# A change to a kernel

A Trainium2 kernel in raw Bass. Each change is traced through the code before it is run; then its result is given, and at the end why.

## The inputs

From the reference program:

~~~python
kernel_name = 'mk_seq_preln_d2_jaxref_r8_88e21c'
~~~

The reference program's inputs, by name, type and shape:

~~~text
L0_attn_x: float32 [16, 256, 128]
L0_attn_W1: float32 [128, 128]
L0_attn_b1: float32 [128]
L0_attn_W2: float32 [128, 16]
L0_attn_b2: float32 [16]
L0_attn_W3: float32 [128, 16]
L0_attn_b3: float32 [16]
L0_attn_A: float32 [128, 16]
L0_ffn_Wr: float32 [128, 9]
L0_ffn_Wg: float32 [9, 128, 352]
L0_ffn_Wu: float32 [9, 128, 352]
L0_ffn_Wd: float32 [9, 352, 128]
L1_attn_Wk: float32 [128, 128]
L1_attn_Wq: float32 [128, 128]
L1_attn_Wv: float32 [128, 128]
L1_attn_Wu: float32 [128, 128]
L1_attn_kln_w: float32 [8]
L1_attn_kln_b: float32 [8]
L1_attn_qln_w: float32 [8]
L1_attn_qln_b: float32 [8]
L1_ffn_centroids: float32 [64, 128]
L1_ffn_expert_biases: float32 [64]
L1_ffn_Ws_up: float32 [128, 64]
L1_ffn_Ws_down: float32 [64, 128]
L1_ffn_W_up: float32 [64, 128, 64]
L1_ffn_W_down: float32 [64, 64, 128]
~~~

## The kernel

This version passes the check below. Parts that the changes do not touch are left out, as marked.

~~~python
from contextlib import ExitStack
import concourse.bass as bass
from concourse import mybir
F32 = mybir.dt.float32
F32R = mybir.dt.float32r
BF16 = mybir.dt.bfloat16
I32 = mybir.dt.int32
ALU = mybir.AluOpType
ACT = mybir.ActivationFunctionType
AX = mybir.AxisListType
ds = bass.ds
P = 128
LN_EPS = 1e-5
BIG = 1.0e30
def apart(eng, passed):
    eng.sem_inc(passed, 1)
class Tickets:
    def __init__(self, eng, sem, base=0):
        self.eng, self.sem, self.base, self.n = eng, sem, base, 0
    def done(self, ins):
        ins.then_inc(self.sem, 1)
        self.n += 1
        return self.n
    def need(self, ticket):
        self.eng.wait_ge(self.sem, self.base + ticket)
    def link(self, ins):
        self.need(self.done(ins))
def bass_two_layers(nc, x, W1, b1, W2, b2, W3, b3, Wr, Wg, Wu, Wd, WkT, WqT, WvT, WuT, kln_w, kln_b, qln_w, qln_b,
                    cent, ebias, Ws_up, Ws_down, W_up, W_down, out):
    B, L, D = x.shape
    T = B * L
    NT = T // P
# ... lines 33 to 38 left out
    SUB = 4
# ... lines 40 to 48 left out
    with ExitStack() as ctx:
        def sb(name, shape, dt):
            return ctx.enter_context(nc.sbuf_tensor(name, shape, dt))
# ... lines 52 to 54 left out
        bank = [ps[:, i, :] for i in range(8)]
        x_res = sb("x_res", [P, NT, D], F32)
        ident = sb("ident", [P, P], F32)
        eps_c = sb("eps_c", [P, 1], F32)
# ... lines 59 to 61 left out
        mv = sb("mv", [P, 2, SUB, 2], F32)
        lnv = sb("lnv", [P, 2, SUB], F32)
        rstd = sb("rstd", [P, 2, SUB], F32)
# ... lines 65 to 82 left out
        bias = sb1("bias", [P, 2, M1], F32)
# ... lines 84 to 106 left out
        base = sb1("base", [P, E1], F32)
# ... lines 108 to 139 left out
        E2, F2 = cent.shape[1], W_up.shape[2]
# ... lines 141 to 148 left out
        wst = sb("wst", [P, 2, WC], F32)
        shf = sb("shf", [P, F2 + D], F32)
        shh = sb("shh", [P, F2 + D], F32R)
        shl = sb("shl", [P, F2 + D], F32R)
        cen_s = sb("cen_s", [P, E2], F32)
        ebi = sb("ebi", [P, E2], F32)
        attn = ExitStack()
        def sb2(name, shape, dt):
            return attn.enter_context(nc.sbuf_tensor(name, shape, dt))
        H = 16
        S = D // H
        HW = 32
        KA, QA = 2, 2
        KS = 3 * S
# ... lines 163 to 176 stand in the diff
        crs = sb2("crs", [P, 2], F32)
        xc = sb2("xc", [P, 2, D], F32)
        xch = sb2("xch", [P, 2, P], F32R)
        xcl = sb2("xcl", [P, 2, P], F32R)
        zs = sb2("zs", [P, 2, 2, 3 * D], F32)
        ms = sb2("ms", [P, 2 * H], F32)
        csq = sb2("csq", [P, 2, 2 * D], F32)
        vsm = sb2("vsm", [P, 2, 2 * H], F32)
# ... lines 185 to 197 stand in the diff
        ot = sb2("ot", [P, 2, 4, 2 * P], F32)
        rc = sb2("rc", [P, 2, H], F32)
        oo = sb2("oo", [P, 2, D], F32)
        ooT = sb2("ooT", [P, 2, P], F32)
        attn.close()
# ... lines 203 to 209 stand in the diff
        bi = sb("bi", [P, SUB, E2], F32)
        m8 = sb("m8", [P, SUB, 8], F32)
        mr = sb("mr", [P, SUB, E2], F32)
        g4 = sb("g4", [P, 6, SUB, E2], F32)
# ... lines 214 to 219 stand in the diff
        hl4 = sb("hl4", [P, 3, TT], F32R)
        oT4 = sb("oT4", [P, TT], F32)
        y4 = sb("y4", [P, 2, SUB, D], F32)
        NU = NP2 + 1
        x_in = [sem(f"x_in{i}") for i in range(4)]
# ... lines 225 to 229 left out
        dve_passed, pool_passed = sem("dve_passed"), sem("pool_passed")
# ... lines 231 to 249 left out
        wd_done, sh_in, sh_done, d_const = (sem(n) for n in (
            "w2_parts", "shared_in", "shared_parts", "d_const"))
        act_d, dve_d = sem("act_d"), sem("dve_d")
        dve_s = sem("dve_s")
        d_mv, d_rs, d_xn, d_T, d_Tc, d_hl, d_af, d_afc, d_ex, d_cs, d_cT, d_cw = (sem(n) for n in (
            "ln4_stats", "ln4_rstd", "ln4_out", "ln4_T", "ln4_T_copied", "x4_parts", "r2_logits", "r2_copied", "r2_exp",
            "r2_weights", "r2_T", "r2_done"))
        u_up, u_cw, u_sg, u_h, u_hh, u_hl, u_dn, u_oT, u_y, u_T = (sem(n) for n in (
# ... lines 258 to 261 left out
        c_mv, c_rs, c_xn, c_xT, c_xh, c_xl, c_z, c_zs, c_cen, c_sq, c_vs, c_rq, c_n, c_wb, c_nh, c_lo, c_dup, c_vp = (
# ... lines 263 to 265 left out
        c_T, c_qT, c_kT, c_S1, c_mx, c_nm, c_T2, c_q2, c_S2, c_P, c_PV, c_OT, c_F1, c_F2, c_F3, c_F4, c_F5, c_F6 = (
# ... lines 267 to 270 left out
        QU = E1 * I1 // (NPIECE // 2 - 1)
        QC = E1 * JC // (NPIECE // 2 - 1)
# ... lines 273 to 277 left out
        DVE_S, DVE_D = 4, 19
# ... lines 279 to 289 left out
        def tiles_of(eng, tile):
            last = T // TT - 1
            tile(0, 0, None, True, True)
            tile(1, 1, (0, 0, 0), True, True)
            with eng.Fori(1, (last - 1) // 2) as it:
                tile(it * 2, 0, (it * 2 - 1, 1, it - 1), True, True)
# ... lines 296 to 301 stand in the diff
            if u % 2:
                eng.wait_ge(u_hlp, t * (NU // 2) + u // 2 + 1)
            else:
                eng.wait_ge(u_hl, t * (NU - NU // 2) + u // 2 + 1)
        def rows(h, n):
            return slice((h % 4) * HW, (h % 4) * HW + n)
# ... lines 308 to 311 left out
        def heads4(v, c):
            return v[:, :, c * D:(c + 1) * D].rearrange("p u (h s) -> p u h s", h=H)
        def over_both(w, c):
            return w[:, c, :, :].rearrange("p h s -> p (h s)").unsqueeze(1).broadcast_to([P, 2, D])
# ... lines 316 to 320 left out
        def _(sp_):
            for i in range(4):
                n = NT // 4
                sp_.dma_start(x_res[:, i * n:(i + 1) * n, :], x_tok[:, i * n:(i + 1) * n, :]).then_inc(x_in[i], 16)
            for o, src in ((0, W1), (D, W2), (D + N, W3)):
                sp_.dma_start(w123[:, o:o + src.shape[1]], src).then_inc(small_in, 16)
            for r in range(2):
                for o, src in ((0, b1), (D, b2), (D + N, b3)):
                    n = src.shape[0]
                    sp_.dma_start(bias[:, r, o:o + n],
                                  src.rearrange("(a n) -> a n", a=1).broadcast_to([P, n])).then_inc(small_in, 16)
# ... lines 332 to 338 left out
            def load_block(b, u):
                src = sp_.value_load(blk_src[0:1, ds(b, 1)], min_val=0, max_val=(E1 - 1) * REG + T)
                sp_.dma_start(xb[:, u, :], xs[ds(src, P), :]).then_inc(xb_in[u], 16)
            for u in range(4):
                sp_.sem_inc(ys_out[u], 16)
            def store_block(b, u):
                sp_.wait_ge(yb_r, b + 1)
                sp_.dma_start(ys[ds(b * P, P), :], yb[:, u, :]).then_inc(ys_out[u], 16)
            sp_.wait_ge(tails, 1)
            for e in range(E1):
                first_row = sp_.value_load(tail[0:1, e:e + 1], min_val=0, max_val=(E1 - 1) * REG + T)
                sp_.dma_start(xs[ds(first_row, P), :], zrow[:, :]).then_inc(tails_in, 16)
# ... lines 351 to 373 left out
            sp_.dma_start(wuT[:, :], WuT).then_inc(c_in, 16)
            for j, w in enumerate((qln_w, kln_w, qln_b, kln_b)):
                sp_.dma_start(ln8[:, j, :], w.rearrange("(a n) -> a n", a=1).broadcast_to([P, S])).then_inc(c_in, 16)
            sp_.dma_start(shf[:, 0:F2], Ws_up).then_inc(sh_in, 16)
            sp_.dma_start(shf[0:F2, F2:F2 + D], Ws_down).then_inc(sh_in, 16)
            sp_.dma_start(cen_s[:, :], cent).then_inc(sh_in, 16)
# ... lines 380 to 400 left out
        def _(pool):
# ... lines 402 to 414 left out
            own.done(pool.affine_select(out=ident[:, :], in_=ident[:, :], compare_op=ALU.not_equal, fill=1.0,
                                        base=0, pattern=[[-1, P]], channel_multiplier=1))
            own.done(pool.affine_select(out=trif[:, :], in_=trif[:, :], compare_op=ALU.is_gt, fill=0.0,
                                        base=0, pattern=[[1, P]], channel_multiplier=-1))
# ... lines 419 to 438 left out
            def gather(b, p):
# ... lines 440 to 442 left out
                pool.tensor_copy(gps[:, p, :], gpi[:, ds(b * (2 * K1), 2 * K1)]).then_inc(gps_r, 1)
# ... lines 444 to 459 left out
            own.done(pool.affine_select(out=identb[:, :], in_=identb[:, :], compare_op=ALU.not_equal, fill=1.0,
                                        base=0, pattern=[[-1, P]], channel_multiplier=1))
            own.done(pool.affine_select(out=mskf[:, 0, :], in_=mskf[:, 0, :], compare_op=ALU.is_ge, fill=-BIG,
                                        base=0, pattern=[[-1, P]], channel_multiplier=1))
            own.done(pool.affine_select(out=mskf[:, 1, :], in_=mskf[:, 1, :], compare_op=ALU.is_ge, fill=-BIG,
                                        base=0, pattern=[[1, P]], channel_multiplier=-1))
# ... lines 466 to 468 left out
            def p1_pool(b, p):
                pool.wait_ge(c_rq, b + 1)
                for n, c in ((1, 1), (2, 0)):
                    cols = slice(c * D, (c + 1) * D)
                    pool.tensor_tensor(heads4(nq[:, 0, :, :], c), heads4(zs[:, p, :, :], c),
                                       rq[:, :, c * H:(c + 1) * H].unsqueeze(3).broadcast_to([P, 2, H, S]),
                                       op=ALU.mult).then_inc(c_n, 1)
                    pool.wait_ge(c_n, b * 2 + n)
                    pool.tensor_tensor(nq[:, 1, :, cols], nq[:, 0, :, cols], over_both(lnw, c), op=ALU.mult).then_inc(pool_w, 1)
                    pool.wait_ge(pool_w, b * 2 + n)
                    pool.tensor_tensor(nq[:, 0, :, cols], nq[:, 1, :, cols], over_both(lnb, c), op=ALU.add).then_inc(c_wb, 1)
            def p1_low(b, p):
# ... lines 481 to 484 left out
                for n, dst, c, o in ((1, ks, 1, S), (2, qs, 0, 2 * S)):
                    pool.wait_ge(c_nh, b * 2 + n)
                    apart(pool, pool_passed)
                    pool.tensor_tensor(dst[:, p, :, :, o:o + S], heads4(nq[:, 0, :, :], c),
                                       dst[:, p, :, :, 0:S].bitcast(F32), op=ALU.subtract).then_inc(c_lo, 1)
            def p2_pool(b, p):
                if not isinstance(b, int) or b >= 2:
                    pool.wait_ge(c_PV, (b - 1) * 4)
                    apart(pool, pool_passed)
                pool.tensor_copy(vp[:, p, :, :, 0:S],
                                 zs[:, p, :, 2 * D:3 * D].rearrange("p u (h s) -> p u h s", h=H)).then_inc(c_vp, 1)
            def parts(c, p, loads):
                pool.wait_ge(w_in[p], loads)
                apart(pool, pool_passed)
                pool.tensor_copy(wh[:, ds(c * WC, WC)], wst[:, p, :]).then_inc(pool_h, 1)
                pool.wait_ge(pool_h, c + 1)
# ... lines 501 to 506 stand in the diff
                if A:
                    gather(i + 4, p)
                if isinstance(i, int) and i == -2:
                    for zeros in (qs[:, :, :, :, :], kz[:, 0, :, :, :], kz[:, 1, :, :, :]):
                        pool.memset(zeros.bitcast(F32), 0.0).then_inc(c_const, 1)
                if M:
                    p2_pool(i + 1, 1 - p)
                if E:
                    parts(i, p, (half + 1) * (16 * WC // D))
# ... lines 516 to 536 stand in the diff
                    apart(pool, pool_passed)
                    pool.tensor_tensor(hl4[:, u % 3, :], h4[:, u % 3, :], hh4[:, u % 3, :].bitcast(F32),
                                       op=ALU.subtract).then_inc(u_hlp, 1)
            tiles_of(pool, pool_tile)
        @block.scalar
        def _(act):
# ... lines 543 to 545 left out
            def rstd_of(own, bufs, ready, stats, n):
                m, l, r = bufs
                act.wait_ge(stats, n + 1)
                own.link(act.activation(l[:, :], m[:, :, 1], ACT.Ln, bias=eps_c[:, 0:1]))
                act.activation(r[:, :], l[:, :], ACT.Exp, scale=-0.5).then_inc(ready, 1)
            def copy_T(dst, first_bank, ready, made, n, s):
                act.wait_ge(made, 2 * n + s + 1)
                act.activation(dst[:, s, :, :].rearrange("p k d -> p (k d)"), bank[first_bank + s][:, :],
                               ACT.Copy).then_inc(ready, 1)
            def w_high(k, arrived, n, src, hi):
                act.wait_ge(arrived, 16 * n)
                act.activation(hi, src, ACT.Copy).then_inc(w_hi, 1)
            def act_round(k, one, two):
                own1, own2 = Tickets(act, act_own, k * ACT_1), Tickets(act, act_own2, (k - 1) * ACT_2)
                r = k - 1
                cols, chunks = slice(r * QU, r * QU + QU), slice(r * QC, r * QC + QC)
# ... lines 562 to 571 left out
                if one:
                    for s in range(2):
# ... lines 574 to 579 left out
                        act.activation(sp[:, s, 0, :, :], sp[:, s, 1, :, :], ACT.Ln, bias=1.0).then_inc(sp1, 1)
                    assert own1.n == ACT_1, own1.n
                if two:
                    act.wait_ge(df2, r + 1)
                    act.activation(r1[:, 4, :], r1[:, 3, :], ACT.Exp).then_inc(ex2, 1)
                    if r >= 2:
                        act.wait_ge(scat[r % 2], SCATTERED * (r // 2))
                    for s in range(2):
                        act.activation(xo[:, r % 2, s * SUB:(s + 1) * SUB, :], xm[:, s, :, :], ACT.Copy).then_inc(xo_r, 1)
# ... lines 589 to 594 left out
            def x_hi(b, v):
                act.wait_ge(xT_r, b + 1)
                act.activation(xbh[:, v, :], bank[0][:, 0:D], ACT.Copy).then_inc(xh_r, 1)
# ... lines 598 to 600 left out
            def h_hi(b, v):
                act.wait_ge(hT_r, b + 1)
                act.activation(hh[:, v, :], bank[2 + v][:, 0:IP], ACT.Copy).then_inc(hh_r, 1)
# ... lines 604 to 619 left out
                    silu(b, b % 2)
                h_hi(b - 1, (b - 1) % 2)
            act.wait_ge(c_in, 16 * 8)
            act.wait_ge(c_cen, 1)
# ... lines 624 to 629 stand in the diff
                b1, b2 = i + 1, i + 2
                def exp(g):
                    if E:
                        act.wait_ge(c_S2, i * 4 + g + 1)
                        if g >= 2 or not isinstance(i, int) or i > 0:
                            act.wait_ge(c_PV, i * 4 + g - 1)
                        act.activation(pt[:, g % 2, 0:2, :, :].rearrange("p b j k -> p (b j k)"),
                                       ps[:, 0:2, :].rearrange("p b k -> p (b k)"), ACT.Exp).then_inc(c_P, 1)
                        act.activation(pt[:, g % 2, 2, :, :].rearrange("p j k -> p (j k)"), bank[2], ACT.Exp).then_inc(c_P, 1)
                def out_copy(g):
                    if E:
                        act.wait_ge(c_PV, i * 4 + g + 1)
                        act.activation(ot[:, p, g, :], bank[6][:, 0:2 * P], ACT.Copy).then_inc(c_OT, 1)
                def q2_copy(b, c):
                    act.wait_ge(c_T2, 2 * b + c + 1)
                    act.activation(q2T[:, 2 * c:2 * c + 2, :].rearrange("p g t -> p (g t)"), bank[7], ACT.Copy).then_inc(
                        c_q2 if c else c_q2d, 1)
                def z_copy(u):
                    if P1:
                        act.wait_ge(c_z, 2 * b2 + u + 1)
                        act.activation(zs[:, p, u, :], bank[7][:, 0:3 * D], ACT.Copy).then_inc(c_zs, 1)
                def doubled(n, dst, c, again):
                    act.wait_ge(c_wb, b2 * 2 + n)
                    act.activation(dst[:, p, :, :, 0:S], heads4(nq[:, 0, :, :], c), ACT.Copy).then_inc(c_nh, 1)
                    act.activation(dst[:, p, :, :, again:again + S], heads4(nq[:, 0, :, :], c), ACT.Copy).then_inc(c_dup, 1)
# ... lines 655 to 658 left out
                if M:
                    act.wait_ge(c_T3, b1 + 1)
                    act.activation(kz[rows(0, KR), 1 - p, :, 0, :], two_banks(3, rows(0, KR)), ACT.Copy)
                if P1:
                    act.wait_ge(c_xT, b2 + 1)
                    act.activation(xch[:, :, :], bank[7][:, 0:2 * P].rearrange("p (u t) -> p u t", u=2),
                                   ACT.Copy).then_inc(c_xh, 1)
                if M:
                    for j in range(1, KA):
                        ins = act.activation(kz[rows(j, KR), 1 - p, :, j, :], two_banks(3, rows(j, KR)), ACT.Copy)
                    ins.then_inc(c_kz, 1)
# ... lines 670 to 675 stand in the diff
                    act.activation(cln[:, :], cmv[:, :, 1], ACT.Ln, bias=eps_c[:, 0:1]).then_inc(act_c, 1)
                    act.wait_ge(act_c, i + 4)
                    act.activation(crs[:, :], cln[:, :], ACT.Exp, scale=-0.5).then_inc(c_rs, 1)
                squares(0)
                exp(1)
                z_copy(1)
                squares(1)
                out_copy(0)
# ... lines 684 to 689 stand in the diff
                    act.wait_ge(act_c2, b2 + 1)
                    act.activation(rq[:, :, :], rql[:, :, :], ACT.Exp, scale=-0.5).then_inc(c_rq, 1)
                exp(2)
                out_copy(2)
                if isinstance(i, int) and i == -2:
                    act.wait_ge(c_const, 4)
                if P1:
                    doubled(1, ks, 1, 2 * S)
                if F:
                    act.wait_ge(c_F3, i)
                    act.activation(ooT[:, :, :], bank[7][:, 0:2 * P].rearrange("p (u t) -> p u t", u=2),
                                   ACT.Copy).then_inc(c_F4, 1)
                exp(3)
# ... lines 703 to 730 stand in the diff
                if u == 0:
                    if not (isinstance(t, int) and t == 0):
                        is_split(act, t, -3)
                    act.activation(h4[r, u % 3, :], bank[u % 3][r, :], ACT.Silu).then_inc(u_sg0, 1)
                else:
                    act.activation(sg4[r, u % 3, :], bank[u % 3][r, :], ACT.Silu).then_inc(u_sg, 1)
            def e_hi(t, u):
                r = slice(0, F2 if u == 0 else P)
# ... lines 739 to 746 left out
                act.activation(hh4[r, u % 3, :], h4[r, u % 3, :], ACT.Copy).then_inc(u_hh, 1)
            def out_copy4(t, p):
                act.wait_ge(u_dn, (t + 1) * NU)
                act.activation(oT4[:, :], bank[5 + 2 * p][:, :], ACT.Copy).then_inc(u_oT, 1)
# ... lines 751 to 772 left out
        def _(dve):
# ... lines 774 to 776 left out
            def stats(own, s, t0, ready):
                for k in range(SUB):
                    last = own.done(dve.bn_stats(out=st[:, s, k, :], in_=x_res[:, ds(t0 + k, 1), :]))
                own.need(last)
                apart(dve, dve_passed)
                for k in range(SUB):
                    ins = dve.bn_aggr(out=mv[:, s, k, :], in_=st[:, s, k, :])
                ins.then_inc(ready, 1)
# ... lines 785 to 802 left out
            def dve_round(k, one, two):
# ... lines 804 to 875 left out
                cols, chunks = slice((r - 1) * QU, r * QU), slice((r - 1) * QC, r * QC)
# ... lines 877 to 995 left out
            def x_lo(b, v):
                dve.wait_ge(xh_r, b + 1)
                dve.tensor_tensor(xbl[:, v, :], bank[0][:, 0:D], xbh[:, v, :].bitcast(F32),
                                  op=ALU.subtract).then_inc(xl_r, 1)
            def h_of(b, v):
                dve.wait_ge(sg_r, b + 1)
                dve.tensor_tensor(hb[:, v, 0:I1], sg[:, v, :], bank[6 + v][:, 0:I1], op=ALU.mult).then_inc(h_r, 1)
            def h_lo(b, v, first):
# ... lines 1004 to 1006 left out
                dve.tensor_tensor(hl[:, v, :], bank[2 + v][:, 0:IP], hh[:, v, :].bitcast(F32),
                                  op=ALU.subtract).then_inc(hl_r, 1)
            def y_out(b, u, again):
# ... lines 1010 to 1012 left out
                dve.tensor_reduce(yb[:, u, :], bank[1][:, 0:2 * D].rearrange("p (h d) -> p d h", h=2),
                                  axis=AX.X, op=ALU.add).then_inc(yb_r, 1)
# ... lines 1015 to 1037 left out
            def add_rows(b, p, loads):
                for u in range(2):
                    dve.wait_ge(yg_in[2 * p + u], loads)
                for c in range(K1):
                    for u in range(2):
# ... lines 1043 to 1045 left out
                        dve.scalar_tensor_tensor(x_res[:, t, :], yg[:, 2 * p + u, c:c + 1, :], wgt[:, t, c],
                                                 x_res[:, t, :], ALU.mult, ALU.add).then_inc(x2_half if c == 0 else x2_r, 1)
            for u in range(4):
                dve.wait_ge(ys_out[u], 16 * (NBLK // 4 + 1))
            dve.sem_inc(c_F6, 1)
            dve.memset(idr[:, 0, :].bitcast(F32), 0.0)
            dve.memset(idr[:, 2, :].bitcast(F32), 0.0).then_inc(c_w, 1)
            dve.wait_ge(c_in, 16 * 8)
            own = Tickets(dve, dve_c1)
            wqk = wqkv[:, 0:2 * D].rearrange("p (g s) -> p g s", s=S)
            own.link(dve.tensor_reduce(ms[:, :], wqk, axis=AX.X, op=ALU.add))
            dve.scalar_tensor_tensor(wqk, ms[:, :].unsqueeze(2).broadcast_to([P, 2 * H, S]), -1.0 / S, wqk,
                                     ALU.mult, ALU.add).then_inc(c_cen, 1)
            dve.wait_ge(c_w, 3)
            dve.tensor_tensor(wql[:, :], wqkv[:, :], wqh[:, :].bitcast(F32), op=ALU.subtract).then_inc(c_w, 1)
            scale = 1.0 / float(S) ** 0.5
            for j, (dst, c) in enumerate(((lnw, 0), (lnw, 1), (lnb, 0), (lnb, 1))):
                ins = dve.tensor_scalar(dst[:, c, :, :], ln8[:, j, :].unsqueeze(1).broadcast_to([P, H, S]),
# ... lines 1064 to 1069 stand in the diff
                    if F:
                        dve.wait_ge(c_F1, 2 * i - 1 + u)
                        o = bank[7][:, :].rearrange("p (h w) -> p h w", w=HW)
                        dve.reciprocal(rc[:, u, :], o[:, :, S]).then_inc(dve_cf, 1)
                        dve.wait_ge(dve_cf, 2 * i - 1 + u)
                        dve.tensor_tensor(oo[:, u, :].rearrange("p (h s) -> p h s", h=H), o[:, :, 0:S],
                                          rc[:, u, :].unsqueeze(2).broadcast_to([P, H, S]), op=ALU.mult).then_inc(c_F2, 1)
                def maxima(g):
                    if M:
                        dve.wait_ge(c_S1, b1 * 4 + g + 1)
                        for u, o in ((0, bank[3].rearrange("p (j k) -> p j k", j=4)),
                                     (1, ps[:, 4:6, :].rearrange("p b (j k) -> p (b j) k", j=2))):
                            ins = dve.tensor_reduce(nm[:, u, 4 * g:4 * g + 4], o, axis=AX.X, op=ALU.max, negate=True)
                        ins.then_inc(c_mx, 1)
                def place_maxima(c):
                    hs = slice(8 * c, 8 * c + 8)
                    dve.wait_ge(c_mx, b1 * 4 + 2 * c + 2)
                    dve.tensor_scalar(nmh[:, :, hs], nm[:, :, hs], 0.0, None, ALU.add).then_inc(dve_nm, 1)
                    dve.wait_ge(dve_nm, b1 * 2 + c + 1)
                    dve.tensor_copy(qs[:, 1 - p, :, hs, KS], nmh[:, :, hs].bitcast(F32))
                    dve.tensor_tensor(qs[:, 1 - p, :, hs, KS + 1], nm[:, :, hs], nmh[:, :, hs].bitcast(F32),
                                      op=ALU.subtract).then_inc(c_nm, 1)
# ... lines 1092 to 1100 left out
                if P1:
                    dve.wait_ge(c_xh, b2 + 1)
                    dve.tensor_tensor(xcl[:, :, :], bank[7][:, 0:2 * P].rearrange("p (u t) -> p u t", u=2),
                                      xch[:, :, :].bitcast(F32), op=ALU.subtract).then_inc(c_xl, 1)
# ... lines 1105 to 1122 left out
                if G:
                    dve.wait_ge(c_rs, b3 + 1)
                    for u in range(2):
                        ins = dve.tensor_scalar(xc[:, u:u + 1, :], x_res[:, ds(b3 * 2 + u, 1), :], cmv[:, u, 0:1],
                                                crs[:, u:u + 1], ALU.subtract, ALU.mult)
                    ins.then_inc(c_xn, 1)
                if P1:
                    dve.wait_ge(c_sq, b2 * 2 + 2)
                    dve.tensor_reduce(vsm[:, :, :], csq[:, :, :].rearrange("p u (g s) -> p u g s", s=S),
                                      axis=AX.X, op=ALU.add).then_inc(c_vs, 1)
# ... lines 1133 to 1141 stand in the diff
                if F:
                    dve.wait_ge(c_F5, i)
# ... lines 1144 to 1223 stand in the diff
                if u >= 3 or not (isinstance(t, int) and t == 0):
                    is_split(dve, t, u - 3)
                dve.tensor_tensor(h4[:, u % 3, :], sg4[:, u % 3, :], bank[3 + u % 2][:, :], op=ALU.mult).then_inc(u_h, 1)
            def e_lo(t, u):
                if u % 2:
                    return
                r = slice(0, F2 if u == 0 else P)
                dve.wait_ge(u_hh, t * NU + u + 1)
                dve.tensor_tensor(hl4[r, u % 3, :], h4[r, u % 3, :], hh4[r, u % 3, :].bitcast(F32),
                                  op=ALU.subtract).then_inc(u_hl, 1)
            def result(t, p, stored=0):
                dve.wait_ge(u_T, t + 1)
                if not isinstance(t, int) or t >= 2:
                    dve.wait_ge(o_out[p], stored * 16 + 16)
                dve.tensor_tensor(y4[:, p, :, :], bank[6][:, :].rearrange("p (k d) -> p k d", k=SUB),
                                  x_res[:, ds(t * SUB, SUB), :], op=ALU.add).then_inc(u_y, 1)
# ... lines 1240 to 1256 left out
        def _(pe):
# ... lines 1258 to 1305 left out
            def x_T(b, u, loads):
# ... lines 1307 to 1309 left out
                pe.transpose(bank[0][:, 0:P], xb[:, u, :], ident[:, :]).then_inc(xT_r, 1)
# ... lines 1311 to 1342 left out
            for b in range(NBLK + 2):
# ... lines 1344 to 1347 left out
                if b + 1 < NBLK:
                    expert[b + 1] = expert_of(b + 1)
                if 1 <= b <= NBLK:
                    h_T(b - 1, (b - 1) % 2)
                if b >= 2:
# ... lines 1353 to 1358 stand in the diff
                    for g in groups:
                        o = bank[first_bank + (g - groups[0]) // 2][:, (g % 2) * 2 * P:(g % 2 + 1) * 2 * P]
                        for u in range(2):
                            ins = pe.matmul(o, src[:, q, u, 4 * g:4 * g + 4, :].rearrange("p h w -> p (h w)"),
                                            idr[:, 1 - u:3 - u, :].rearrange("p a k -> p (a k)"),
                                            start=u == 0, stop=u == 1)
                    return ins
                def scores_k(g):
                    if E:
                        if g > 0 or not isinstance(i, int) or i > 0:
# ... lines 1369 to 1384 left out
                        ins.then_inc(c_S2, 1)
                def scores_q(g):
                    if M:
# ... lines 1388 to 1402 left out
                        ins.then_inc(c_S1, 1)
                def values(g):
                    if E:
                        pe.wait_ge(c_P, (i * 4 + g) * 2 + 1)
                        if g == 0:
                            pe.wait_ge(c_vp, i + 1)
# ... lines 1409 to 1424 left out
                def att_T(u):
                    if F:
# ... lines 1427 to 1430 left out
                        else:
                            pe.wait_ge(c_F6, i)
# ... lines 1433 to 1447 left out
                def with_maxima(q, b, c):
                    pe.wait_ge(c_nm, 2 * b + c + 1)
                    turned(qs, q, 7, (2 * c, 2 * c + 1)).then_inc(c_T2, 1)
# ... lines 1451 to 1459 left out
                if P1:
                    pe.wait_ge(c_xn, b2 + 1)
                    if not isinstance(i, int) or i > 0:
                        pe.wait_ge(c_F6, i)
# ... lines 1464 to 1470 left out
                if M:
# ... lines 1472 to 1475 left out
                    turned(qs, 1 - p, 5, range(4)).then_inc(c_T, 1)
# ... lines 1477 to 1483 left out
                if E:
                    if P1:
                        pe.wait_ge(c_zs, 2 * i + 6)
                    else:
                        pe.wait_ge(c_F6, i)
# ... lines 1489 to 1499 stand in the diff
                        ins = pe.transpose(bank[7][:, u * P:(u + 1) * P], oo[:, u, :], ident[:, :])
                    ins.then_inc(c_F3, 1)
                scores_q(3)
                if M:
# ... lines 1504 to 1511 left out
                if F:
                    if M:
                        wait_q2(pe, b1, 0)
                    pe.wait_ge(c_F4, i)
                    for u in range(2):
# ... lines 1517 to 1544 stand in the diff
                if u == 0:
                    pe.wait_ge(d_hl, t + 1)
                    pe.wait_ge(d_cw, t + 1)
                first = isinstance(t, int) and t == 0
# ... lines 1549 to 1554 left out
                if u == 0:
                    o, hi, lo = bank[0][0:F2, :], shh[:, 0:F2], shl[:, 0:F2]
                else:
                    c = slice((u - 1) * P, u * P)
# ... lines 1559 to 1561 left out
                pe.matmul(o, lo, xh4[:, p, :], start=False, stop=True).then_inc(u_up, 1)
                if u > 0:
# ... lines 1564 to 1567 left out
                    pe.matmul(bank[3 + u % 2][:, :], selr[:, 2 * u - 2:2 * u, :].rearrange("p e f -> p (e f)"), cwT[:, p, :], start=True, stop=True).then_inc(u_cw, 1)
# ... lines 1569 to 1582 left out
            def out_T(t):
                pe.wait_ge(u_oT, t + 1)
                if isinstance(t, int) and t == T // TT - 1:
                    pe.wait_ge(u_y, t)
# ... lines 1587 to 1634 left out
~~~

## The check

Each version is built for the chip and then run in the instruction-level simulator with its race detector on. The run must end, and the outputs must be finite and agree with the reference within bounds. A version can fail by a data race, a semaphore race, a deadlock, NaN or inf, wrong values, a read of memory that it has not written, or a refusal by the build. The simulator fills memory that was never written with NaN and refuses most reads of bytes that still belong to an earlier tile. The race detector takes semaphore waits and drains, with what follows from them, as order. Queue order serves between TensorE's matmuls and transposes, except in the row-tile case below; on another engine it does not order a compute instruction's write after an earlier compute instruction's read, whatever the distance. It also counts as data races, when nothing orders them, two engines on one PSUM bank and 32-partition quadrant, reads included; two matmuls from different row tiles of one tiling mode into one bank and quadrant; and two Pool instructions in which different Q7 cores both read or both write the same 16 partitions, the cores being counted from each operand's start partition. A wait on an engine's compute instruction covers its earlier compute instructions. Most reads of SBUF or PSUM bytes last written under another tensor's name are refused, padding included.

## Change 1, to the kernel above

~~~diff
--- before.py
+++ after.py
@@ -163,14 +163,9 @@
         wqkv = sb2("wqkv", [P, 3 * D], F32)
         wqh = sb2("wqh", [P, 3 * D], F32R)
         wql = sb2("wql", [P, 3 * D], F32R)
-        wuT = sb2("wuT", [P, D], F32)
         ln8 = sb2("ln8", [P, 4, S], F32)
         lnw = sb2("lnw", [P, 2, H, S], F32)
         lnb = sb2("lnb", [P, 2, H, S], F32)
-        identb = sb2("identb", [P, P], BF16)
-        idr = sb2("idr", [P, 3, P], F32R)
-        mskf = sb2("mskf", [P, 2, P], F32)
-        msk = sb2("msk", [P, 2, 4, P], BF16)
         cst = sb2("cst", [P, 2, 6], F32)
         cmv = sb2("cmv", [P, 2, 2], F32)
         cln = sb2("cln", [P, 2], F32)
@@ -185,13 +180,19 @@
         rql = sb2("rql", [P, 2, 2 * H], F32)
         rq = sb2("rq", [P, 2, 2 * H], F32)
         nq = sb2("nq", [P, 2, 2, 2 * D], F32)
-        qs = sb2("qs", [P, 2, 2, H, HW], F32R)
         ks = sb2("ks", [P, 2, 2, H, HW], F32R)
-        vp = sb2("vp", [P, 2, 2, H, S + 1], F32)
         qT = sb2("qT", [P, 4, 2 * P], F32R)
-        q2T = sb2("q2T", [P, 4, 2 * P], F32R)
         KR = KS + 2
         kz = sb2("kz", [P, 2, 4, 4, 2 * P], F32R)
+        wuT = sb2("wuT", [P, D], F32)
+        identb = sb2("identb", [P, P], BF16)
+        idr = sb2("idr", [P, 3, P], F32R)
+        mskf = sb2("mskf", [P, 2, P], F32)
+        msk = sb2("msk", [P, 2, 4, P], BF16)
+        qs = sb2("qs", [P, 2, 2, H, HW], F32R)
+        vp = sb2("vp", [P, 2, 2, H, S + 1], F32)
+        q2T = sb2("q2T", [P, 4, 2 * P], F32R)
+        id64 = sb2("id64", [P, E2], F32)
         nm = sb2("nm", [P, 2, H], F32)
         nmh = sb2("nmh", [P, 2, H], F32R)
         pt = sb2("pt", [P, 2, 3, 4, P], F32)
@@ -203,7 +204,6 @@
         xh4 = sb("xh4", [P, 2, TT], F32R)
         xl4 = sb("xl4", [P, 2, TT], F32R)
         cwT = sb("cwT", [P, 2, TT], F32R)
-        selr = sb("selr", [P, E2, F2], F32R)
         xnT4 = sb("xnT4", [P, SUB, P], F32)
         xm4 = sb("xm4", [P, SUB, D], F32)
         af = sb("af", [P, SUB, E2], F32)
@@ -214,6 +214,7 @@
         s4 = sb("s4", [P, 3, SUB], F32)
         cwh = sb("cwh", [P, SUB, E2], F32R)
         cs = sb("cs", [P, SUB, 2 * E2], F32)
+        selr = sb("selr", [P, E2, F2], F32R)
         sg4 = sb("sg4", [P, 3, TT], F32)
         h4 = sb("h4", [P, 3, TT], F32)
         hh4 = sb("hh4", [P, 3, TT], F32R)
@@ -296,6 +297,8 @@
                 tile(it * 2 + 1, 1, (it * 2, 0, it), True, True)
             tile(last - 1, 0, (last - 2, 1, last // 2 - 1), True, False)
             tile(last, 1, (last - 1, 0, last // 2), False, False)
+        def x4_bank(n):
+            return bank[3] if isinstance(n, int) and n == 0 else bank[6]
         def is_split(eng, t, u):
             if u < 0:
                 t, u = t - 1, NU + u
@@ -501,6 +504,21 @@
                 apart(pool, pool_passed)
                 pool.tensor_tensor(wl[:, ds(c * WC, WC)], wst[:, p, :], wh[:, ds(c * WC, WC)].bitcast(F32),
                                    op=ALU.subtract).then_inc(wd_done, 1)
+            def shared_parts():
+                pool.wait_ge(sh_in, 16 * 4)
+                for rows_, cols in ((slice(0, P), slice(0, F2)), (slice(0, F2), slice(F2, F2 + D))):
+                    pool.tensor_copy(shh[rows_, cols], shf[rows_, cols]).then_inc(sh_done, 1)
+                pool.wait_ge(sh_done, 2)
+                for rows_, cols in ((slice(0, P), slice(0, F2)), (slice(0, F2), slice(F2, F2 + D))):
+                    pool.tensor_tensor(shl[rows_, cols], shf[rows_, cols], shh[rows_, cols].bitcast(F32),
+                                       op=ALU.subtract).then_inc(sh_done, 1)
+            def expert_rows():
+                pool.tensor_tensor(id64[:, :], ident[:, 0:E2], ident[:, E2:2 * E2], op=ALU.add).then_inc(d_const, 1)
+                pool.wait_ge(c_S1, 4 * B)
+                pool.wait_ge(c_S2, 4 * (B - 1))
+                pool.wait_ge(d_const, 1)
+                apart(pool, pool_passed)
+                pool.tensor_copy(selr[:, :, :], id64[:, :].unsqueeze(2).broadcast_to([P, E2, F2])).then_inc(d_const, 1)
             def pool_turn(i, half, p, E, F, M, P1, G, A):
                 if isinstance(i, int) and i == -3:
                     return
@@ -516,21 +534,11 @@
                 if P1:
                     p1_pool(i + 2, p)
                     p1_low(i + 2, p)
+                if i == B - 2:
+                    shared_parts()
+                if i == B - 1:
+                    expert_rows()
             turns(pool_turn, pool)
-            pool.wait_ge(sh_in, 16 * 4)
-            for rows_, cols in ((slice(0, P), slice(0, F2)), (slice(0, F2), slice(F2, F2 + D))):
-                pool.tensor_copy(shh[rows_, cols], shf[rows_, cols]).then_inc(sh_done, 1)
-            pool.wait_ge(sh_done, 2)
-            for rows_, cols in ((slice(0, P), slice(0, F2)), (slice(0, F2), slice(F2, F2 + D))):
-                pool.tensor_tensor(shl[rows_, cols], shf[rows_, cols], shh[rows_, cols].bitcast(F32),
-                                   op=ALU.subtract).then_inc(sh_done, 1)
-            pool.wait_ge(c_F6, B + 1)
-            sel_f = selr[:, :, :].bitcast(F32)
-            pool.memset(sel_f, 0.0).then_inc(d_const, 1)
-            for k in range(2):
-                pool.wait_ge(d_const, k + 1)
-                pool.affine_select(out=selr[:, :, :], in_=sel_f, compare_op=ALU.not_equal, fill=1.0,
-                                   base=-k * E2, pattern=[[-1, E2], [0, F2]], channel_multiplier=1).then_inc(d_const, 1)
             def pool_tile(t, p, before, N, S):
                 for u in range(1, NU, 2):
                     pool.wait_ge(u_hh, t * NU + u + 1)
@@ -624,6 +632,20 @@
             act.activation(wqh[:, :], wqkv[:, :], ACT.Copy).then_inc(c_w, 1)
             act.activation(idr[:, 1, :], ident[:, :], ACT.Copy).then_inc(c_w, 1)
             act.wait_ge(c_w, 6)
+            def x4_rstd(n, p):
+                act.wait_ge(d_mv, n + 1)
+                act.activation(lnv[:, p, :], mv[:, p, :, 1], ACT.Ln, bias=eps_c[:, 0:1]).then_inc(act_d, 1)
+                act.wait_ge(act_d, n + 1)
+                act.activation(rstd[:, p, :], lnv[:, p, :], ACT.Exp, scale=-0.5).then_inc(d_rs, 1)
+            def x4_T(n, p):
+                act.wait_ge(d_T, n + 1)
+                act.activation(xnT4[:, :, :].rearrange("p k t -> p (k t)"), x4_bank(n)[:, :], ACT.Copy).then_inc(d_Tc, 1)
+            def x4_exp(n, p):
+                act.wait_ge(d_afc, n + 1)
+                act.activation(g4[:, 0, :, :], af[:, :, :], ACT.Exp, scale=-1.0).then_inc(d_ex, 1)
+            def x4_weights(n, p):
+                act.wait_ge(d_cT, n + 1)
+                act.activation(cwT[:, p, :], x4_bank(n)[:, :], ACT.Copy).then_inc(d_cw, 1)
             def act_turn(i, half, p, E, F, M, P1, G, A):
                 if i == -3:
                     act.preload_act_table_set(TABLE)
@@ -670,6 +692,9 @@
                     act.wait_ge(c_T, b1 + 1)
                     act.activation(qT[:, :, :], two_banks(5, rows(0, P)), ACT.Copy).then_inc(c_qT, 1)
                 exp(0)
+                if i == B - 1:
+                    for n in range(2):
+                        x4_rstd(n, n)
                 z_copy(0)
                 if G:
                     act.wait_ge(c_mv, i + 4)
@@ -684,6 +709,8 @@
                 if E:
                     q2_copy(i, 1)
                 out_copy(1)
+                if i == B - 1:
+                    x4_T(0, 0)
                 if P1:
                     act.wait_ge(c_vs, b2 + 1)
                     act.activation(rql[:, :, :], vsm[:, :, :], ACT.Ln, bias=eps_c[:, 0:1], scale=1.0 / S).then_inc(act_c2, 1)
@@ -703,28 +730,13 @@
                 if M:
                     q2_copy(b1, 0)
                 out_copy(3)
+                if i == B - 1:
+                    x4_exp(0, 0)
+                if i == B:
+                    x4_weights(0, 0)
                 if P1:
                     doubled(2, qs, 0, S)
             turns(act_turn, act)
-            def x4_rstd(n, p):
-                act.wait_ge(d_mv, n + 1)
-                act.activation(lnv[:, p, :], mv[:, p, :, 1], ACT.Ln, bias=eps_c[:, 0:1]).then_inc(act_d, 1)
-                act.wait_ge(act_d, n + 1)
-                act.activation(rstd[:, p, :], lnv[:, p, :], ACT.Exp, scale=-0.5).then_inc(d_rs, 1)
-            def x4_T(n, p):
-                act.wait_ge(d_T, n + 1)
-                act.activation(xnT4[:, :, :].rearrange("p k t -> p (k t)"), bank[6][:, :], ACT.Copy).then_inc(d_Tc, 1)
-            def x4_exp(n, p):
-                act.wait_ge(d_afc, n + 1)
-                act.activation(g4[:, 0, :, :], af[:, :, :], ACT.Exp, scale=-1.0).then_inc(d_ex, 1)
-            def x4_weights(n, p):
-                act.wait_ge(d_cT, n + 1)
-                act.activation(cwT[:, p, :], bank[6][:, :], ACT.Copy).then_inc(d_cw, 1)
-            for n in range(2):
-                x4_rstd(n, n)
-            x4_T(0, 0)
-            x4_exp(0, 0)
-            x4_weights(0, 0)
             def e_silu(t, u):
                 act.wait_ge(u_up, t * NU + u + 1)
                 r = slice(0, F2 if u == 0 else P)
@@ -1064,6 +1076,74 @@
                                         scale if c == 0 else 1.0, None, ALU.mult)
                 if j % 2:
                     ins.then_inc(c_w, 1)
+            def x4_stats(n, p):
+                own = Tickets(dve, dve_s, n * DVE_S)
+                stats(own, p, n * SUB, d_mv)
+                assert own.n == DVE_S
+            def flat(v):
+                return v.rearrange("p k e -> p (k e)")
+            def routing(n, p):
+                own = Tickets(dve, dve_d, n * DVE_D)
+                def norm():
+                    dve.wait_ge(d_rs, n + 1)
+                    for k in range(SUB):
+                        ins = dve.tensor_scalar(xm4[:, k:k + 1, :], x_res[:, ds(n * SUB + k, 1), :], mv[:, p, k, 0:1],
+                                                rstd[:, p, k:k + 1], ALU.subtract, ALU.mult)
+                    ins.then_inc(d_xn, 1)
+                def high():
+                    dve.wait_ge(d_Tc, n + 1)
+                    apart(dve, dve_passed)
+                    own.done(dve.tensor_copy(xh4[:, p, :], flat(xnT4[:, :, :])))
+                def low():
+                    own.need(1)
+                    dve.tensor_tensor(xl4[:, p, :], flat(xnT4[:, :, :]), xh4[:, p, :].bitcast(F32),
+                                      op=ALU.subtract).then_inc(d_hl, 1)
+                def affinity():
+                    dve.wait_ge(d_af, n + 1)
+                    dve.tensor_copy(af[:, :, :], x4_bank(n)[:, 0:SUB * E2].rearrange("p (k e) -> p k e", e=E2)).then_inc(d_afc, 1)
+                def biased():
+                    dve.wait_ge(d_afc, n + 1)
+                    own.done(dve.tensor_tensor(bi[:, :, :], af[:, :, :],
+                                               ebi[:, :].unsqueeze(1).broadcast_to([P, SUB, E2]), op=ALU.add))
+                def largest():
+                    own.need(own.n)
+                    apart(dve, dve_passed)
+                    for k in range(SUB):
+                        own.done(dve.max(out=m8[:, k, :], in_=bi[:, k, :]))
+                def replaced():
+                    own.need(own.n)
+                    apart(dve, dve_passed)
+                    for k in range(SUB):
+                        own.done(dve.match_replace(out=mr[:, k, :], in_to_replace=m8[:, k, :], in_values=bi[:, k, :],
+                                                   imm_value=-BIG))
+                def chosen():
+                    own.need(own.n)
+                    own.done(dve.tensor_tensor(g4[:, 1, :, :], mr[:, :, :], bi[:, :, :], op=ALU.not_equal))
+                def sigmoid():
+                    dve.wait_ge(d_ex, n + 1)
+                    own.done(dve.tensor_scalar(g4[:, 2, :, :], g4[:, 0, :, :], 1.0, None, ALU.add))
+                def then(op):
+                    def step():
+                        own.need(own.n)
+                        own.done(op())
+                    return step
+                def weights():
+                    own.need(own.n)
+                    apart(dve, dve_passed)
+                    dve.tensor_copy(cs[:, :, 0:E2], cwh[:, :, :].bitcast(F32))
+                    dve.tensor_tensor(cs[:, :, E2:2 * E2], g4[:, 5, :, :], cwh[:, :, :].bitcast(F32),
+                                      op=ALU.subtract).then_inc(d_cs, 1)
+                    assert own.n == DVE_D, own.n
+                return [norm, high, low, affinity, biased, largest, replaced, chosen, sigmoid,
+                        then(lambda: dve.reciprocal(g4[:, 3, :, :], g4[:, 2, :, :])),
+                        then(lambda: dve.tensor_tensor(g4[:, 4, :, :], g4[:, 3, :, :], g4[:, 1, :, :], op=ALU.mult)),
+                        then(lambda: dve.tensor_reduce(s4[:, 0, :], g4[:, 4, :, :], axis=AX.X, op=ALU.add)),
+                        then(lambda: dve.tensor_scalar(s4[:, 1, :], s4[:, 0, :], 1e-8, None, ALU.add)),
+                        then(lambda: dve.reciprocal(s4[:, 2, :], s4[:, 1, :])),
+                        then(lambda: dve.tensor_tensor(g4[:, 5, :, :], g4[:, 4, :, :],
+                                                       s4[:, 2, :].unsqueeze(2).broadcast_to([P, SUB, E2]), op=ALU.mult)),
+                        then(lambda: dve.tensor_scalar(cwh[:, :, :], g4[:, 5, :, :], 0.0, None, ALU.add)),
+                        weights]
             def dve_turn(i, half, p, E, F, M, P1, G, A):
                 b1, b2 = i + 1, i + 2
                 def attended(u):
@@ -1133,9 +1213,26 @@
                 maxima(1)
                 if M:
                     place_maxima(0)
+                if i == B - 1:
+                    for n in range(2):
+                        x4_stats(n, n)
+                    first_norm()
                 attended(0)
+                if i == B - 1:
+                    first_high()
+                    first_low()
+                    first_affinity()
+                    first_biased()
+                    first_largest()
+                if i == B:
+                    for step in first_weights:
+                        step()
                 maxima(2)
                 attended(1)
+                if i == B - 1:
+                    first_replaced()
+                    first_chosen()
+                    first_sigmoid()
                 maxima(3)
                 if M:
                     place_maxima(1)
@@ -1144,80 +1241,10 @@
                     t = ds((i - 1) * 2, 2)
                     dve.tensor_tensor(x_res[:, t, :], bank[7][:, 0:2 * D].rearrange("p (u d) -> p u d", u=2),
                                       x_res[:, t, :], op=ALU.add).then_inc(c_F6, 1)
+            (first_norm, first_high, first_low, first_affinity, first_biased, first_largest, first_replaced, first_chosen,
+             first_sigmoid, *first_weights) = routing(0, 0)
             turns(dve_turn, dve)
-            def x4_stats(n, p):
-                own = Tickets(dve, dve_s, n * DVE_S)
-                stats(own, p, n * SUB, d_mv)
-                assert own.n == DVE_S
-            def flat(v):
-                return v.rearrange("p k e -> p (k e)")
-            def routing(n, p):
-                own = Tickets(dve, dve_d, n * DVE_D)
-                def norm():
-                    dve.wait_ge(d_rs, n + 1)
-                    for k in range(SUB):
-                        ins = dve.tensor_scalar(xm4[:, k:k + 1, :], x_res[:, ds(n * SUB + k, 1), :], mv[:, p, k, 0:1],
-                                                rstd[:, p, k:k + 1], ALU.subtract, ALU.mult)
-                    ins.then_inc(d_xn, 1)
-                def high():
-                    dve.wait_ge(d_Tc, n + 1)
-                    apart(dve, dve_passed)
-                    own.done(dve.tensor_copy(xh4[:, p, :], flat(xnT4[:, :, :])))
-                def low():
-                    own.need(1)
-                    dve.tensor_tensor(xl4[:, p, :], flat(xnT4[:, :, :]), xh4[:, p, :].bitcast(F32),
-                                      op=ALU.subtract).then_inc(d_hl, 1)
-                def affinity():
-                    dve.wait_ge(d_af, n + 1)
-                    dve.tensor_copy(af[:, :, :], bank[6][:, 0:SUB * E2].rearrange("p (k e) -> p k e", e=E2)).then_inc(d_afc, 1)
-                def biased():
-                    dve.wait_ge(d_afc, n + 1)
-                    own.done(dve.tensor_tensor(bi[:, :, :], af[:, :, :],
-                                               ebi[:, :].unsqueeze(1).broadcast_to([P, SUB, E2]), op=ALU.add))
-                def largest():
-                    own.need(own.n)
-                    apart(dve, dve_passed)
-                    for k in range(SUB):
-                        own.done(dve.max(out=m8[:, k, :], in_=bi[:, k, :]))
-                def replaced():
-                    own.need(own.n)
-                    apart(dve, dve_passed)
-                    for k in range(SUB):
-                        own.done(dve.match_replace(out=mr[:, k, :], in_to_replace=m8[:, k, :], in_values=bi[:, k, :],
-                                                   imm_value=-BIG))
-                def chosen():
-                    own.need(own.n)
-                    own.done(dve.tensor_tensor(g4[:, 1, :, :], mr[:, :, :], bi[:, :, :], op=ALU.not_equal))
-                def sigmoid():
-                    dve.wait_ge(d_ex, n + 1)
-                    own.done(dve.tensor_scalar(g4[:, 2, :, :], g4[:, 0, :, :], 1.0, None, ALU.add))
-                def then(op):
-                    def step():
-                        own.need(own.n)
-                        own.done(op())
-                    return step
-                def weights():
-                    own.need(own.n)
-                    apart(dve, dve_passed)
-                    dve.tensor_copy(cs[:, :, 0:E2], cwh[:, :, :].bitcast(F32))
-                    dve.tensor_tensor(cs[:, :, E2:2 * E2], g4[:, 5, :, :], cwh[:, :, :].bitcast(F32),
-                                      op=ALU.subtract).then_inc(d_cs, 1)
-                    assert own.n == DVE_D, own.n
-                return [norm, high, low, affinity, biased, largest, replaced, chosen, sigmoid,
-                        then(lambda: dve.reciprocal(g4[:, 3, :, :], g4[:, 2, :, :])),
-                        then(lambda: dve.tensor_tensor(g4[:, 4, :, :], g4[:, 3, :, :], g4[:, 1, :, :], op=ALU.mult)),
-                        then(lambda: dve.tensor_reduce(s4[:, 0, :], g4[:, 4, :, :], axis=AX.X, op=ALU.add)),
-                        then(lambda: dve.tensor_scalar(s4[:, 1, :], s4[:, 0, :], 1e-8, None, ALU.add)),
-                        then(lambda: dve.reciprocal(s4[:, 2, :], s4[:, 1, :])),
-                        then(lambda: dve.tensor_tensor(g4[:, 5, :, :], g4[:, 4, :, :],
-                                                       s4[:, 2, :].unsqueeze(2).broadcast_to([P, SUB, E2]), op=ALU.mult)),
-                        then(lambda: dve.tensor_scalar(cwh[:, :, :], g4[:, 5, :, :], 0.0, None, ALU.add)),
-                        weights]
             STEP_AT = (10, 13, 14, 15, 16, 17, 18, 19, 20, 21, 22, 23, 24, 25, 26, 27, 28)
-            for n in range(2):
-                x4_stats(n, n)
-            for step in routing(0, 0):
-                step()
             def e_h(t, u):
                 dve.wait_ge(u_sg, t * NP2 + u)
                 dve.wait_ge(u_cw, t * NP2 + u)
@@ -1353,6 +1380,23 @@
                     down(b - 2, b % 2, expert.pop(b - 2))
             pe.wait_ge(c_in, 16 * 8)
             pe.wait_ge(c_w, 6)
+            def x4_turned(n, free):
+                pe.wait_ge(d_xn, n + 1)
+                if free is not None:
+                    pe.wait_ge(u_y, free)
+                for k in range(SUB):
+                    ins = pe.transpose(x4_bank(n)[:, k * P:(k + 1) * P], xm4[:, k, :], ident[:, :])
+                ins.then_inc(d_T, 1)
+            def x4_logits(n):
+                pe.wait_ge(d_Tc, n + 1)
+                for k in range(SUB):
+                    ins = pe.matmul(x4_bank(n)[:, k * E2:(k + 1) * E2], xnT4[:, k, :], cen_s[:, :], start=True, stop=True)
+                ins.then_inc(d_af, 1)
+            def x4_weights(n):
+                pe.wait_ge(d_cs, n + 1)
+                for k in range(SUB):
+                    ins = pe.transpose(x4_bank(n)[:, k * P:(k + 1) * P], cs[:, k, :], ident[:, :])
+                ins.then_inc(d_cT, 1)
             def pe_turn(i, half, p, E, F, M, P1, G, A):
                 b1, b2 = i + 1, i + 2
                 def turned(src, q, first_bank, groups):
@@ -1489,11 +1533,18 @@
                     with_maxima(p, i, 1)
                 values(1)
                 scores_k(2)
+                if i == B - 1:
+                    x4_turned(0, None)
                 att_T(0)
                 scores_q(2)
                 values(2)
+                if i == B:
+                    x4_weights(0)
                 att_T(1)
                 scores_k(3)
+                if i == B - 1:
+                    pe.wait_ge(sh_in, 16 * 4)
+                    x4_logits(0)
                 if F:
                     pe.wait_ge(c_F2, 2 * i)
                     for u in range(2):
@@ -1517,28 +1568,7 @@
                         ins = pe.matmul(bank[7][:, u * D:(u + 1) * D], ooT[:, u, :], wuT[:, :], start=True, stop=True)
                     ins.then_inc(c_F5, 1)
             turns(pe_turn, pe)
-            def x4_turned(n, free):
-                pe.wait_ge(d_xn, n + 1)
-                if free is not None:
-                    pe.wait_ge(u_y, free)
-                for k in range(SUB):
-                    ins = pe.transpose(bank[6][:, k * P:(k + 1) * P], xm4[:, k, :], ident[:, :])
-                ins.then_inc(d_T, 1)
-            def x4_logits(n):
-                pe.wait_ge(d_Tc, n + 1)
-                for k in range(SUB):
-                    ins = pe.matmul(bank[6][:, k * E2:(k + 1) * E2], xnT4[:, k, :], cen_s[:, :], start=True, stop=True)
-                ins.then_inc(d_af, 1)
-            def x4_weights(n):
-                pe.wait_ge(d_cs, n + 1)
-                for k in range(SUB):
-                    ins = pe.transpose(bank[6][:, k * P:(k + 1) * P], cs[:, k, :], ident[:, :])
-                ins.then_inc(d_cT, 1)
-            pe.wait_ge(sh_in, 16 * 4)
-            x4_turned(0, None)
-            x4_logits(0)
-            x4_weights(0)
-            pe.wait_ge(d_const, 3)
+            pe.wait_ge(d_const, 2)
             pe.wait_ge(sh_done, 4)
             pe.wait_ge(wd_done, NC)
             def e_up(t, p, u):
~~~

### Trace

1. The diff, hunk by hunk.
- Attention tensors: `wuT`, `identb`, `idr`, `mskf`, `msk`, `qs`, `vp`, `q2T` move behind `kz`; `id64` is new.
- Tensors after `attn.close()`: `selr` moves behind `cs`.
- `x4_bank(n)` is `bank[3]` for n = 0, else `bank[6]`.
- Pool: `shared_parts` runs at turn B-2 and `expert_rows` at B-1. The `c_F6 >= B + 1` wait, the memset and two `affine_select`s go. `d_const` now ends at 2.
- ACT: the two `x4_rstd` follow `exp(0)` at B-1, `x4_T` follows `out_copy(1)`, `x4_exp` follows `out_copy(3)`, and `x4_weights` comes at turn B.
- DVE: stats and norm come before `attended(0)` at B-1; more steps follow it and `attended(1)`; the remainder runs at turn B.
- PE: transposes, logits and weight transposes sit inside turns B-1 and B; the wait becomes `d_const >= 2`.

2. Shapes. With D = 128 and H = 16, `S = D // H` gives S = 8, and the KS + 2 columns of `KS = 3 * S` fit inside HW = 32. `cs` has 2·E2 columns transposed into P rows, so E2 = 64. Two `selr` experts fill 128 columns, so F2 = 64. TT = 512.

3. Attention offsets in bytes from the common base, small alignment aside: wqkv 0, wqh 1536, wql 3072, ln8 4608, lnw 4736, lnb 5760, cst to crs 6784..6864, xc 6864, xch 7888, xcl 8912, zs 9936..16080, ms to 16208, csq to 18256, vsm, rql and rq to 19024, nq to 23120, ks to 31312, qT to 35408, kz to 68176, then the moved group.

4. Later tensors from the same base: xh4 0..4096, xl4 to 8192, cwT to 12288, xnT4 to 14336, xm4 14336..16384, af to 17408, bi to 18432, m8 to 18560, mr to 19584, g4 to 25728, s4 to 25776, cwh to 26800, cs to 28848, selr to 45232, sg4 to 51376, h4 to 57520, hh4 to 63664, hl4 to 69808. Those from xh4 to selr are now written during attention, so each needs the old user to have finished.

5. Is `id64` right? Row p of `ident[:, 0:64] + ident[:, 64:128]` is 1 at column p mod 64, which is what the two removed selects made. `d_const` reaches 1, Pool waits on it, the broadcast copy makes 2, and PE waits for 2. Both are SBUF operands, legal on Pool. The count closes.

6. Is selr's space free? It covers ks's end, qT and kz from 35408 to 45232, all in kz parity 0 (35408..51792). `c_S1 >= 4 * B` ends the qT reads. `c_S2 >= 4 * (B - 1)` ends the scores of batch B-2. With B even, batch B-1 uses parity 1, so this closes. Were B odd, batch B-1 would still read parity 0 and the wait would be too short.

7. Bank 3: at B-1, M is off, so `scores_q` and the key copies no longer use it. The transposes wait on `d_xn`, the logits on `d_Tc`, DVE on `d_af`, and the weight transposes on `d_cs`. Each handoff between engines is waited on.

8. Can the new order deadlock? At B-1, DVE needs `d_rs` (ACT after `exp(0)`), and ACT needs `d_mv`, already given. `first_high` waits for `x4_T`, which needs PE's `values(1)` and `x4_turned`; those need only norm. `first_affinity` needs `x4_logits`, behind `att_T(1)`; `attended(0)` is already issued. `first_sigmoid` needs `x4_exp` behind `out_copy(3)`; `attended(1)` has been issued for `c_F3`. At turn B the PE weight transposes stand between the two `att_T`, as the DVE steps stand between the two `attended`. No cycle appears.

9. xh4 and xl4 cover wqkv to xch, used last in the P1 part at turn B-3. The `lnb` reads precede `c_wb`, which ACT waits for in `doubled`; ACT's later `d_Tc` carries that to DVE. This closes.

10. xnT4 at 12288..14336 lies over zs. The last zs reader is `p2_pool(B-1, ...)` at Pool turn B-2, copying the value columns and giving `c_vp` = B. ACT writes xnT4 after `out_copy(1)`, which waits for `c_PV >= 4(B-1) + 2`. PE's `values(0)` of that batch waited for `c_vp >= i + 1` = B. The order holds.

11. xm4 at 14336..16384 is also over zs. zs parity 1 is 13008..16080, with its value columns at 14032..14544 and 15568..16080. For B even, batch B-1 has parity 1, and both ranges meet xm4. Is DVE's norm behind `p2_pool(B-1)`? Norm waits only for `d_rs >= 1`. ACT gives that after `exp(0)`, whose waits are `c_S2 >= 4(B-1) + 1` and `c_PV >= 4(B-1) - 1`. The latter belongs to batch B-2, whose `values(0)` waited for `c_vp >= B-1`, one short.

12. Could `c_S2` carry it? `scores_k(0)` makes the input of `exp(0)`, and `values(0)`, the only printed wait on `c_vp`, needs the `c_P` of that same exp. So `exp(0)` and `x4_rstd` cannot rest on `values(0)` of batch B-1. Pool's other signals at turn B-2 are `pool_h`, `wd_done` and `sh_done`; no printed DVE, ACT or PE wait takes them before norm. `c_lo` for batch B-1 dates from turn B-3. DVE's `attended(0)` comes after norm. At turn B-2 DVE last waits for `c_F5 >= B-2`, which does not reach it either. Some waits in the PE, ACT and DVE turns are left out and cannot be checked.

13. So Pool's read of `zs[:, 1, :, 2 * D:3 * D]` and DVE's write of `xm4` share bytes with no printed order. Before, norm followed all turns and so `values` of batch B-1. In time Pool probably reads a turn earlier, so values may come out right; the detector judges order, not timing.

14. Other places: af, bi, mr and g4 cover csq, vsm, rql, rq and nq, finished in P1; nq's last Pool reads end in `c_lo`, which the score path needs. cwh and cs lie over nq's successor ks, finished with the key transposes of B-1. hl4 reaches wuT and idr only after PE leaves the turns. The stats read x_res tiles 0 to 7, with residuals already added if B is large enough. `id64` grows space by 256 bytes.

15. Weighing: the finding rests on offsets computed from fully listed declarations and on the absence of a `c_vp >= B` chain before norm. An unseen wait could close it. Odd B would open the kz overlap of step 6 instead. No hang, unwritten read or value fault was found. The forecast is a data race on the bytes shared by zs and xm4.

Verdict before the run: it fails with a data race (chance of passing: 30 in 100).

### Result

The version failed with a data race.

~~~text
RaceCondition: Single-core race (core 0)
WRITE(xm4) without proper synchronization with prior op READ(zs) which is Pool instruction #362, but this WRITE is only synchronized with Pool instructions through #361.
Prior Instruction I-1549 :  PL TensorCopy out=[dt.float32@vp_set+288:[[576, 128], [9, 32], [1, 8]]] in=[dt.float32@zs_set+1024:[[1536, 128], [384, 2], [1, 128]]]  update:S[v_spread]++1
Current Instruction I-6244 : DVE TensorScalarPtr wait:S[ln4_rstd]>=1 out=[dt.float32@xm4_set:[[512, 128], [1, 128]]] in=[dt.float32@x_res_set:[[4096, 128], [1, 128]], dt.float32@mv_set:[[16, 128], [1, 1]], dt.float32@rstd_set:[[8, 128], [1, 1]]] op0=AluOpType.subtract reverse0=False op1=AluOpType.mult reverse1=False apply_transpose=False is_tensor_scalar_addr=False is_scalar_tensor_tensor=False is_tensor_tensor_scan=False negate_second_output=False 
~~~

## Trying a fix

Steps 11 to 13 found this fault. The Pool read `zs_set+1024`, counted in elements, is the value columns of parity 1 (768 + 256), read by `p2_pool(B - 1, ...)`; `WRITE(xm4)` is `norm`, whose `ln4_rstd` wait reaches only Pool #361. It lacks `c_vp >= B`, the `v_spread` count.

~~~diff
--- before.py
+++ after.py
@@ -1217,4 +1217,5 @@
                     for n in range(2):
                         x4_stats(n, n)
+                    dve.wait_ge(c_vp, B)
                     first_norm()
                 attended(0)
~~~

`p2_pool` gives one `c_vp` per batch, so `B` counts the last value copy, on zs parity 1, and nothing increments it later. Pool reaches that copy at turn B-2, before `shared_parts`, and needs only `c_PV >= 4 * (B - 2)`, so no cycle with DVE's turn B-1 appears. No space or ticket count changes. The remaining risk is another overlap among the moved tensors, hidden by this first report and resting on left-out waits. Chance of passing: 80 in 100.

The patched version passed the check.

The run confirms that the added wait on `c_vp` removes the race and brings no deadlock or second reported fault; the patched version was not run on a chip. It cures the fault, since the write now follows the very copy that reads those bytes. It gives up only the chance for `norm` to run beside that late copy. The moved work keeps its place in turn `B - 1`, and no other printed place needs mending.

## Why change 1 failed

The rule comes from the message and the code: a write over another tensor's bytes must be ordered, by waits or drains and what follows from them, after the last reads and writes of them on other engines. Before the change the end of all turns gave that. The Trainium skill's big-picture page also calls unsynchronised access to the same memory a real hazard.

On a chip a late Pool would read normalised data as attention values. The copy sits a turn earlier, so this would be rare (not run).

The trace in hindsight. The forecast was right, and by the real cause. Steps 11 and 12 decided it, and recounting their offsets, semaphore values and turn numbers shows no error. Step 12's list of Pool's other signals at turn B-2 is incomplete: `apart` also increments `pool_passed` there. No printed wait takes it, so the conclusion stands. Step 14 is incomplete too: by the offsets of steps 3 and 4, `g4` runs to 25728 and so also covers the start of `ks`, which ends with the key transposes and not in P1. Step 12 rested partly on left-out waits; the message confirms that none of them orders the pair. The open doubt of step 6 about odd B is settled: `x_res` has 4096 elements per partition, so 32 tiles, at two per batch B = 16, which is even. The kz overlap is therefore no fault here, and the patched version keeps the same `expert_rows` waits.

To carry over. When work is moved ahead of the end of a phase whose tensors share its bytes, add up the offsets and trace, for the last reads and writes of each covered tensor on every other engine and, TensorE's matmuls and transposes apart except in the row-tile case, on the same engine, a chain of waits or drains to the new write. Check that the chain reaches the last batch and not the one before it.
